# A change to a kernel

A Trainium2 kernel in Tile for eight cores. Each change is traced through the code before it is run; then its result is given, and at the end why.

## The inputs

From the reference program:

~~~python
kernel_name = 'mk_xattn_seq_d1_seqx_r4_c0a098'
~~~

The reference program's inputs, by name, type and shape, before any split over the cores:

~~~text
x: bfloat16 [2, 1024, 256]
ctx_768: bfloat16 [2, 154, 192]
L0_xattn_ln1_g: bfloat16 [256]
L0_xattn_ln1_b: bfloat16 [256]
L0_xattn_ln2_g: bfloat16 [256]
L0_xattn_ln2_b: bfloat16 [256]
L0_xattn_ln3_g: bfloat16 [256]
L0_xattn_ln3_b: bfloat16 [256]
L0_xattn_sa_wq: bfloat16 [256, 1024]
L0_xattn_sa_wk: bfloat16 [256, 1024]
L0_xattn_sa_wv: bfloat16 [256, 1024]
L0_xattn_sa_wo: bfloat16 [1024, 256]
L0_xattn_sa_bo: bfloat16 [256]
L0_xattn_ca_wq: bfloat16 [256, 1024]
L0_xattn_ca_wk: bfloat16 [192, 1024]
L0_xattn_ca_wv: bfloat16 [192, 1024]
L0_xattn_ca_wo: bfloat16 [1024, 256]
L0_xattn_ca_bo: bfloat16 [256]
L0_xattn_ff_w1: bfloat16 [256, 2048]
L0_xattn_ff_b1: bfloat16 [2048]
L0_xattn_ff_w2: bfloat16 [1024, 256]
L0_xattn_ff_b2: bfloat16 [256]
~~~

## The kernel

This version passes the check below.

~~~python
import contextlib
import functools
import concourse.bass as bass
from concourse import masks, mybir
from concourse.kernels.custom_comms.operand import DstId, remote_transfer
from concourse.libnrt import (
    TRN2_NUM_CORES_PER_NODE,
    PhysicalAddress,
    get_dma_mask_from_physical,
    logical_to_physical_core_id,
)
BF = mybir.dt.bfloat16
F32 = mybir.dt.float32
ACT = mybir.ActivationFunctionType
ALU = mybir.AluOpType
NODE = TRN2_NUM_CORES_PER_NODE
CHIP = [list(range(8))]
EPS = 1e-5
NH = 16
VW = 65
KW = 512
CW = KW + 2 * 4 * VW
XK = 2 * 154
XW = XK + 2 * 4 * VW
def input_shard_spec():
    return {
        "x": ("core_a", ("core_b", "hbm"), None),
        "ctx_768": ("core_a", None, None),
        "L0_xattn_ca_wk": (None, ("core_b", "hbm")),
        "L0_xattn_ca_wv": (None, ("core_b", "hbm")),
    }
@functools.cache
def phys_table(node):
    return tuple(logical_to_physical_core_id(lg, node, trn_type="TRN2") for lg in range(NODE))
@functools.cache
def routes(node, lg, targets):
    ps = phys_table(node)
    per = min(16, min(bin(get_dma_mask_from_physical(ps[lg], ps[t])).count("1") for t in targets)) // len(targets)
    taken, out = 0, []
    for t in targets:
        free = get_dma_mask_from_physical(ps[lg], ps[t]) & ~taken
        mine = [e for e in range(16) if free >> e & 1][:per]
        assert len(mine) == per
        m = sum(1 << e for e in mine)
        taken |= m
        out.append((t, m))
    return tuple(out)
def arms_n():
    return NODE if phys_table(0) == phys_table(1) else 4 * NODE
def send_to(node, lg, targets, src, dst_of):
    ps = phys_table(node)
    res = []
    for t, m in routes(node, lg, targets):
        pa = PhysicalAddress.from_phys(ps[t])
        dst, sem = dst_of(t)
        res.append(
            remote_transfer(
                dst_ids=[DstId(rid=pa.rid, pnc=pa.pnc)], dma_engine_mask=m, remote_sem=sem, src=src, dst=dst
            )
        )
    return res
def kernel(tc, ins, outs):
    nc = tc.nc
    I = {k.replace("L0_xattn_", ""): v for k, v in ins.items()}
    out = outs[0]
    SYNC = mybir.DependencyInfo(mybir.DependencyClass.Sync, mybir.DependencyReason.DATA)
    ENG = mybir.EngineType
    with (
        tc.sbuf_pool(name="const", bufs=1) as cp,
        tc.sbuf_pool(name="work", bufs=3) as wp,
        tc.psum_pool(name="psc", bufs=2) as pss,
        tc.psum_pool(name="psa", bufs=2) as psa,
        tc.psum_pool(name="psm", bufs=2) as psm,
        contextlib.ExitStack() as stack,
    ):
        x_sb = cp.tile([128, 2, 256], BF, name="x_sb")
        nc.sync.dma_start(out=x_sb[:], in_=I["x"].rearrange("o (t p) d -> p (o t) d", p=128))
        vec1 = cp.tile([4, 128], BF, name="vec1")
        for i, n in enumerate(("ln1_g", "ln1_b")):
            nc.scalar.dma_start(out=vec1[2 * i : 2 * i + 2, :], in_=I[n].rearrange("(a b) -> a b", b=128))
        wqkv = cp.tile([128, 3, 2, 1024], BF, name="wqkv")
        WQ = ("sa_wk", "sa_wq", "sa_wv")
        for lo, hi in ((0, 256), (256, 1024)):
            for j, n in enumerate(WQ):
                nc.sync.dma_start(out=wqkv[:, j, :, lo:hi], in_=I[n].rearrange("(k p) n -> p k n", p=128)[:, :, lo:hi])
        ctx_sb = cp.tile([77, 2, 192], BF, name="ctx_sb")
        cwk = cp.tile([96, 2, 256], BF, name="cwk")
        cwv = cp.tile([96, 2, 256], BF, name="cwv")
        nc.sync.dma_start(out=ctx_sb[:], in_=I["ctx_768"].rearrange("o (t p) d -> p (o t) d", p=77))
        nc.sync.dma_start(out=cwk[:], in_=I["ca_wk"].rearrange("(k p) n -> p k n", p=96))
        nc.sync.dma_start(out=cwv[:], in_=I["ca_wv"].rearrange("(k p) n -> p k n", p=96))
        vec2 = cp.tile([24, 128], BF, name="vec2")
        bo = cp.tile([128, 3, 256], BF, name="bo")
        wo = cp.tile([128, 8, 256], BF, name="wo")
        cwq = cp.tile([128, 2, 1024], BF, name="cwq")
        cwo = cp.tile([128, 8, 256], BF, name="cwo")
        w1 = cp.tile([128, 2, 2048], BF, name="w1")
        w2 = cp.tile([128, 8, 256], BF, name="w2")
        def late_loads(after):
            dmas = []
            for i, n in enumerate(("ln2_g", "ln2_b", "ln3_g", "ln3_b")):
                dmas.append((vec2[2 * i : 2 * i + 2, :], I[n].rearrange("(a b) -> a b", b=128)))
            dmas.append((vec2[8:24, :], I["ff_b1"].rearrange("(a b) -> a b", b=128)))
            for j, n in enumerate(("sa_bo", "ca_bo", "ff_b2")):
                dmas.append((bo[:, j], I[n][:].unsqueeze(0).to_broadcast([128, 256])))
            dmas += [
                (wo[:], I["sa_wo"].rearrange("(k p) n -> p k n", p=128)),
                (cwq[:], I["ca_wq"].rearrange("(k p) n -> p k n", p=128)),
                (cwo[:], I["ca_wo"].rearrange("(k p) n -> p k n", p=128)),
                (w1[:], I["ff_w1"].rearrange("(k p) n -> p k n", p=128)),
                (w2[:], I["ff_w2"].rearrange("(k p) n -> p k n", p=128)),
            ]
            for o, i in dmas:
                d = nc.sync.dma_start(out=o, in_=i)
                tc.add_manual_dep(d.ins, after.ins.name, SYNC, reason="after the exchange starts")
        warm = cp.tile([128, 512], BF, name="warm")
        nc.vector.memset(warm[:], 0.0)
        ident = cp.tile([128, 128], BF, name="ident")
        masks.make_identity(nc, ident[:])
        neghalf = cp.tile([128, 2], F32, name="neghalf")
        nc.gpsimd.memset(neghalf[:], -0.5)
        nc.scalar.preload_act_table(ACT.Exp)
        def ps1(shape, dt=F32):
            return psm.tile(shape, dt, tag="m", name="m")
        def heat(ap, n):
            for _ in range(n):
                nc.tensor.matmul(ap, lhsT=warm[:, 0:128], rhs=warm[:], start=True, stop=True, skip_group_check=True)
        def pacc():
            return psa.tile([128, 512], F32, tag="acc", name="acc")
        def psc():
            return pss.tile([128, 2, 512], F32, tag="sc", name="sc")
        vec1T = cp.tile([128, 4], F32, name="vec1T")
        vec2T = cp.tile([128, 24], F32, name="vec2T")
        def ln_stats(src, name):
            st = wp.tile([128, 6], F32, tag="st", name="st")
            nc.vector.bn_stats(out=st[:], in_=src)
            mv = wp.tile([128, 2], F32, tag="mv", name="mv")
            nc.vector.bn_aggr(out=mv[:], in_=st[:])
            ve = wp.tile([128, 1], F32, tag="ve", name="ve")
            nc.vector.tensor_scalar(out=ve[:], in0=mv[:, 1:2], scalar1=EPS, scalar2=None, op0=ALU.add)
            rs = wp.tile([128, 1], F32, tag="rs", name="rs")
            nc.gpsimd.tensor_tensor(out=rs[:], in0=ve[:], in1=neghalf[:, 0:1], op=ALU.pow)
            xh = wp.tile([128, 256], BF, tag="xh", name="xh")
            nc.vector.tensor_scalar(
                out=xh[:], in0=src, scalar1=mv[:, 0:1], scalar2=rs[:], op0=ALU.subtract, op1=ALU.mult
            )
            return xh
        def ln_stats2():
            mv = wp.tile([128, 2, 2], F32, tag="mv2", name="mv2")
            for t in range(2):
                st = wp.tile([128, 6], F32, tag="st", name="st")
                nc.vector.bn_stats(out=st[:], in_=x_sb[:, t])
                nc.vector.bn_aggr(out=mv[:, t], in_=st[:])
            ve = wp.tile([128, 2], F32, tag="ve2", name="ve2")
            nc.vector.tensor_scalar(out=ve[:], in0=mv[:, :, 1], scalar1=EPS, scalar2=None, op0=ALU.add)
            rs = wp.tile([128, 2], F32, tag="rs2", name="rs2")
            nc.gpsimd.tensor_tensor(out=rs[:], in0=ve[:], in1=neghalf[:], op=ALU.pow)
            res = []
            for t in range(2):
                xh = wp.tile([128, 256], BF, tag="xh", name="xh")
                nc.vector.tensor_scalar(out=xh[:], in0=x_sb[:, t], scalar1=mv[:, t, 0:1], scalar2=rs[:, t : t + 1],
                                        op0=ALU.subtract, op1=ALU.mult)
                res.append(xh)
            return res
        def ln_T(xh, g, b, hT, col, act=False):
            if act:
                tps = [ps1([128, 128], BF), psa.tile([128, 128], BF, tag="acc", name="acc")]
            else:
                tp = ps1([128, 2, 128], BF)
                tps = [tp[:, k] for k in range(2)]
            for k in range(2):
                nc.tensor.transpose(tps[k][:], xh[:, k * 128 : k * 128 + 128], ident[:])
            for k in range(2):
                o = hT[:, k, col : col + 128]
                if act and k:
                    nc.scalar.activation(out=o, in_=tps[k][:], func=ACT.Identity, scale=g[:, k : k + 1], bias=b[:, k : k + 1])
                else:
                    nc.vector.tensor_scalar(out=o, in0=tps[k][:], scalar1=g[:, k : k + 1], scalar2=b[:, k : k + 1],
                                            op0=ALU.mult, op1=ALU.add)
        qT = [cp.tile([128, 2, 256], BF, name=f"qT{c}") for c in range(4)]
        kv = [cp.tile([128, CW], BF, name=f"kv{c}") for c in range(4)]
        kvr = [[cp.tile([128, CW], BF, name=f"kvr{c}{i}") for i in range(3)] for c in range(4)]
        gath = [cp.tile([128, 7, 256], BF, name=f"gath{t}") for t in range(2)]
        hT = cp.tile([128, 2, 256], BF, name="hT")
        def kv_views(ap):
            kt = ap[:, 0:KW].rearrange("p (r n) -> p r n", r=2)
            va = ap[:, KW:CW].rearrange("p (t h e) -> p t h e", t=2, h=4)
            return kt, va
        for c in range(4):
            nc.gpsimd.memset(kv_views(kv[c])[1][:, :, :, 64:65], 1.0)
        kxo = cp.tile([128, XW], BF, name="kxo")
        kx = [cp.tile([128, XW], BF, name=f"kx{c}") for c in range(4)]
        def kx_views(ap):
            return (ap[:, 0:XK].rearrange("p (r n) -> p r n", r=2),
                    ap[0:77, XK:XW].rearrange("p (t h e) -> p t h e", t=2, h=4))
        def proj_k(c, j=0, dst=None, eng=None):
            kp = ps1([128, 2, 256]) if j == 0 else pacc()[:].rearrange("p (r n) -> p r n", r=2)
            for r in range(2):
                for k in range(2):
                    lo = c * 256 + r * 128
                    nc.tensor.matmul(kp[:, r], lhsT=wqkv[:, j, k, lo : lo + 128], rhs=hT[:, k],
                                     start=(k == 0), stop=(k == 1))
            if j == 0:
                nc.vector.tensor_copy(out=kv_views(kv[c])[0], in_=kp[:])
            elif c == 0:
                nc.scalar.copy(out=qT[c][:], in_=kp[:])
            else:
                nc.vector.tensor_copy(out=qT[c][:], in_=kp[:])
        def proj_v(c):
            va = kv_views(kv[c])[1]
            vp = ps1([128, 2, 256])
            for t in range(2):
                for k in range(2):
                    nc.tensor.matmul(vp[:, t], lhsT=hT[:, k, t * 128 : t * 128 + 128],
                                     rhs=wqkv[:, 2, k, c * 256 : c * 256 + 256], start=(k == 0), stop=(k == 1))
            src = vp[:].rearrange("p t (h e) -> p t h e", h=4)
            if c == 0:
                return nc.vector.tensor_copy(out=va[:, :, :, 0:64], in_=src)
            return nc.scalar.copy(out=va[:, :, :, 0:64], in_=src)
        ctxT = cp.tile([96, 2, 154], BF, name="ctxT")
        def f_vec2():
            vps = ps1([128, 24], BF)
            nc.tensor.transpose(vps[:], vec2[:], ident[0:24, 0:24])
            nc.vector.tensor_copy(out=vec2T[:], in_=vps[:])
        def f_ctxT():
            cps = ps1([96, 2, 2, 78], BF)
            for k in range(2):
                for t in range(2):
                    nc.tensor.transpose(cps[:, k, t, 0:77], ctx_sb[:, t, k * 96 : k * 96 + 96], ident[0:77, 0:77])
            nc.vector.tensor_copy(out=ctxT[:].rearrange("p k (t n) -> p k t n", t=2), in_=cps[:, :, :, 0:77])
        def f_k2():
            kp = ps1([128, 2, 154])
            for r in range(2):
                for k in range(2):
                    nc.tensor.matmul(kp[:, r], lhsT=cwk[:, k, r * 128 : r * 128 + 128],
                                     rhs=ctxT[:, k], start=(k == 0), stop=(k == 1))
            nc.vector.tensor_copy(out=kx_views(kxo)[0], in_=kp[:])
        def f_v2():
            vp = ps1([77, 2, 256])
            for t in range(2):
                for k in range(2):
                    nc.tensor.matmul(vp[:, t], lhsT=ctxT[:, k, t * 77 : t * 77 + 77], rhs=cwv[:, k],
                                     start=(k == 0), stop=(k == 1))
            nc.vector.tensor_copy(out=kx_views(kxo)[1][:, :, :, 0:64], in_=vp[:].rearrange("p t (h e) -> p t h e", h=4))
        class Chunk:
            def __init__(self, qsel, ksel, vsel, part, oT, c):
                self.q, self.k, self.v, self.part, self.oT, self.c = qsel, ksel, vsel, part, oT, c
                self.acc = None
                self.pts = {}
            def qk(self, u, items):
                n = len(items)
                part = self.part
                sc = psc()
                for s, (r, kt) in enumerate(items):
                    for hh in range(2):
                        lo = hh * 64
                        nc.tensor.matmul(sc[0:part, hh, s * 128 : s * 128 + 128],
                                         lhsT=self.k(r, kt)[lo : lo + 64], rhs=self.q(r)[lo : lo + 64],
                                         start=True, stop=True)
                pt = wp.tile([128, 2, 512], BF, tag="pt", name="pt", bufs=12)
                nc.scalar.activation(out=pt[0:part], in_=sc[0:part], func=ACT.Exp, scale=0.125)
                self.pts[u] = (pt, items)
            def pv(self, u, last=False):
                first = self.acc is None
                if first:
                    self.acc = pacc()
                pt, items = self.pts.pop(u)
                for s, (r, kt) in enumerate(items):
                    for hh in range(2):
                        idx = r * 2 + hh
                        nc.tensor.matmul(self.acc[:, idx * VW : idx * VW + VW],
                                         lhsT=pt[0 : self.part, hh, s * 128 : s * 128 + 128], rhs=self.v(r, kt, hh),
                                         start=first, stop=last and s >= len(items) - 2, skip_group_check=True)
                        first = False
            def norm(self):
                a = self.acc[:, 0 : 4 * VW].rearrange("p (h e) -> p h e", e=VW)
                rr = wp.tile([128, 4], F32, tag="r", name="r")
                nc.vector.reciprocal(out=rr[:], in_=a[:, :, 64])
                self.o = wp.tile([128, 256], BF, tag="o", name="o")
                nc.vector.tensor_tensor(
                    out=self.o[:].rearrange("p (h e) -> p h e", e=64), in0=a[:, :, 0:64],
                    in1=rr[:].unsqueeze(2).to_broadcast([128, 4, 64]), op=ALU.mult,
                )
            def trans(self):
                tp = ps1([128, 2, 128], BF)
                for j in range(2):
                    nc.tensor.transpose(tp[:, j], self.o[:, j * 128 : j * 128 + 128], ident[:])
                nc.vector.tensor_copy(out=self.oT[:, 2 * self.c : 2 * self.c + 2], in_=tp[:])
        def self_chunk(t, c, oT):
            def src(kt):
                return kv_views(kv[c][:] if kt < 2 else kvr[c][kt // 2 - 1][:])
            return Chunk(
                lambda r: qT[c][:, r, t * 128 : t * 128 + 128],
                lambda r, kt: src(kt)[0][:, r, (kt % 2) * 128 : (kt % 2) * 128 + 128],
                lambda r, kt, hh: src(kt)[1][:, kt % 2, r * 2 + hh],
                128, oT, c,
            )
        def cross_chunk(c, q2T, oT):
            return Chunk(
                lambda r: q2T[:, 2 * c + r],
                lambda r, kt: kx_views(kx[c])[0][:, r, kt * 77 : kt * 77 + 77],
                lambda r, kt, hh: kx_views(kx[c])[1][:, kt, 2 * r + hh],
                77, oT, c,
            )
        ops = {}
        def out_proj_a(key, oT, w, n=6):
            ops[key] = ps1([128, 256])
            for j in range(n):
                nc.tensor.matmul(ops[key][:], lhsT=oT[:, j], rhs=w[:, j], start=(j == 0), stop=False)
        def out_proj_b(key, oT, w, res, dst, n=6):
            ps = ops.pop(key)
            for j in range(n, 8):
                nc.tensor.matmul(ps[:], lhsT=oT[:, j], rhs=w[:, j], start=False, stop=(j == 7))
            nc.vector.tensor_tensor(out=dst, in0=ps[:], in1=res, op=ALU.add)
        def T(shape, dt, name):
            return [cp.tile(shape, dt, name=f"{name}{t}") for t in range(2)]
        xb, x1, x1b, x2, x2b = (T([128, 256], F32, n) for n in ("xb", "x1", "x1b", "x2", "x2b"))
        oT, oT2, q2T, fT = (T([128, 8, 128], BF, n) for n in ("oT", "oT2", "q2T", "fT"))
        h2T, h3T = (T([128, 2, 128], BF, n) for n in ("h2T", "h3T"))
        y = T([128, 256], BF, "y")
        ge = [[cp.tile([128, 512], F32, name=f"ge{t}{g}") for g in range(2)] for t in range(2)]
        def p_out1a(t):
            nc.gpsimd.tensor_tensor(out=xb[t][:], in0=x_sb[:, t], in1=bo[:, 0], op=ALU.add)
            out_proj_a((1, t), oT[t], wo)
        def p_out1b(t):
            out_proj_b((1, t), oT[t], wo, xb[t][:], x1[t][:])
        xh2, xh3 = {}, {}
        def p_ln2a(t):
            xh2[t] = ln_stats(x1[t][:], "2")
            nc.gpsimd.tensor_tensor(out=x1b[t][:], in0=x1[t][:], in1=bo[:, 1], op=ALU.add)
        def p_ln2b(t):
            ln_T(xh2[t], vec2T[:, 0:2], vec2T[:, 2:4], h2T[t], 0, act=t == 1)
        qps = {}
        def p_q2h(t, g, n):
            qps[t, g] = ps1([128, 4, 128])
            heat(qps[t, g][:].rearrange("p a b -> p (a b)"), n)
        def p_q2(t, g):
            qp = qps[t, g] if (t, g) in qps else ps1([128, 4, 128])
            for j in range(4):
                for k in range(2):
                    nc.tensor.matmul(qp[:, j], lhsT=cwq[:, k, (4 * g + j) * 128 : (4 * g + j) * 128 + 128],
                                     rhs=h2T[t][:, k], start=(k == 0), stop=(k == 1))
            if t:
                nc.scalar.copy(out=q2T[t][:, 4 * g : 4 * g + 4], in_=qp[:])
            else:
                nc.vector.tensor_copy(out=q2T[t][:, 4 * g : 4 * g + 4], in_=qp[:])
        def p_out2a(t):
            out_proj_a((2, t), oT2[t], cwo)
        def p_out2b(t):
            out_proj_b((2, t), oT2[t], cwo, x1b[t][:], x2[t][:])
        def p_ln3a(t):
            xh3[t] = ln_stats(x2[t][:], "3")
            nc.gpsimd.tensor_tensor(out=x2b[t][:], in0=x2[t][:], in1=bo[:, 2], op=ALU.add)
        def p_ln3b(t):
            ln_T(xh3[t], vec2T[:, 4:6], vec2T[:, 6:8], h3T[t], 0, act=t == 1)
        fps = {}
        def p_gate(t, g):
            ps = pacc()
            for j in range(4):
                m = 4 * g + j
                for k in range(2):
                    nc.tensor.matmul(ps[:, j * 128 : j * 128 + 128], lhsT=w1[:, k, 1024 + m * 128 : 1152 + m * 128],
                                     rhs=h3T[t][:, k], start=(k == 0), stop=(k == 1))
            for j in range(4):
                m = 4 * g + j
                nc.scalar.activation(out=ge[t][g][:, j * 128 : j * 128 + 128], in_=ps[:, j * 128 : j * 128 + 128],
                                     func=ACT.Gelu, bias=vec2T[:, 16 + m : 17 + m])
        def p_a(t, g):
            if t not in fps:
                fps[t] = psc()
            for j in range(4):
                m = 4 * g + j
                ps = fps[t][:, g, j * 128 : j * 128 + 128]
                for k in range(2):
                    nc.tensor.matmul(ps, lhsT=w1[:, k, m * 128 : m * 128 + 128], rhs=h3T[t][:, k],
                                     start=(k == 0), stop=(k == 1))
            for j in range(4):
                m = 4 * g + j
                nc.vector.scalar_tensor_tensor(out=fT[t][:, m], in0=fps[t][:, g, j * 128 : j * 128 + 128],
                                               scalar=vec2T[:, 8 + m : 9 + m], in1=ge[t][g][:, j * 128 : j * 128 + 128],
                                               op0=ALU.add, op1=ALU.mult)
        def p_ff2(t):
            ps = ps1([128, 256])
            for m in range(8):
                nc.tensor.matmul(ps[:], lhsT=fT[t][:, m], rhs=w2[:, m], start=(m == 0), stop=(m == 7))
            nc.vector.tensor_tensor(out=y[t][:], in0=ps[:], in1=x2b[t][:], op=ALU.add)
        LOC = [(r, kt) for kt in range(2) for r in range(2)]
        REM = [[(r, kt) for kt in (2 * i, 2 * i + 1) for r in range(2)] for i in (2, 1, 3)]
        S = {(t, c): self_chunk(t, c, oT[t]) for t in range(2) for c in range(4)}
        X = {(t, c): cross_chunk(c, q2T[t], oT2[t]) for t in range(2) for c in range(4)}
        cc = stack.enter_context(
            tc.collective(replica_groups=CHIP, shared_outs=[k[:] for k in sum(kvr, []) + kx + gath], sems=12)
        )
        CH = [(t, c) for t in range(2) for c in range(4)]
        order = tc.manual_schedule(engines={ENG.PE, ENG.Activation})
        with order:
            wps = psc()
            heat(wps[:, 0], 9)
            vps = ps1([128, 4], BF)
            nc.tensor.transpose(vps[:], vec1[:], ident[0:4, 0:4])
            nc.vector.tensor_copy(out=vec1T[:], in_=vps[:])
            xh = ln_stats2()
            nc.gpsimd.memset(kxo[:], 1.0)
            ln_T(xh[0], vec1T[:, 0:2], vec1T[:, 2:4], hT, 0, act=True)
            ln_T(xh[1], vec1T[:, 0:2], vec1T[:, 2:4], hT, 128, act=True)
            gate = None
            pend = []
            for c in range(4):
                for part in range(3):
                    if part == 0:
                        proj_k(c)
                    elif part == 1:
                        proj_k(c, 1)
                    else:
                        g = proj_v(c)
                        if c == 3:
                            gate = g
                        pend += [(0, c), (1, c)]
                    if part != 1 and (c or part == 2) and part != 2 and pend:
                        k = pend.pop(0)
                        S[k].qk(0, LOC)
                    elif part == 2 and c and pend:
                        k = pend.pop(0)
                        S[k].qk(0, LOC)
            f_ctxT()
            for k, f in zip(pend, (f_k2, f_v2)):
                S[k].qk(0, LOC)
                f()
            assert len(pend) == 2
            S[CH[0]].pv(0)
            S[CH[1]].pv(0)
        late_loads(gate)
        for arm in tc.SwitchCoreId([ENG.Pool], n=arms_n()):
            lg, node = arm.logical, arm.node_id_4 & 1
            me = lg % 4
            def own(c):
                if c < 4:
                    to = {lg ^ 1: (kvr[c][0][:], cc.sems[5 + c].sem), lg ^ 2: (kvr[c][1][:], cc.sems[c].sem)}
                else:
                    to = {t: (kx[me][:], cc.sems[9 if t != lg ^ 2 else 4].sem) for t in (lg, lg ^ 1, lg ^ 2)}
                cc.remote_dma_fused(send_to(node, lg, tuple(to), kv[c][:] if c < 4 else kxo[:], to.get))
            def forward(c):
                src = kvr[c][1] if c < 4 else kx[me ^ 2]
                dst = kvr[c][2] if c < 4 else src
                cc.wait_inc(cc.sems[c], 8 if c < 4 else 5, acquire=[src[:]])
                cc.remote_dma_fused(send_to(node, lg, (lg ^ 1,), src[:], lambda t: (dst[:], cc.sems[5 + c].sem)))
            for f, c in ((own, 0), (own, 1), (own, 2), (forward, 0), (own, 3), (forward, 1), (own, 4), (forward, 2),
                         (forward, 3), (forward, 4)):
                f(c)
        for c in range(4):
            cc.wait_inc(cc.sems[5 + c], 24, acquire=[kvr[c][0][:], kvr[c][2][:]])
        cc.wait_inc(cc.sems[9], 26, acquire=[k[:] for k in kx])
        fill1 = [None, lambda: p_out1a(0), lambda: p_out1b(0), lambda: p_ln2a(0), None, lambda: p_ln2b(0),
                 lambda: p_q2(0, 0), lambda: p_q2(0, 1)]
        fills = {(3, 2): [f_vec2], (4, 2): fill1}
        with tc.manual_schedule(engines={ENG.PE, ENG.Activation}):
            units = [(i, u) for i in range(8) for u in (1, 2, 3)]
            queue = []
            trans = []
            def finish_unit(i):
                n, u = units[i]
                ch = S[CH[n]]
                if u == 2 and 0 < n < 7:
                    S[CH[n + 1]].pv(0)
                ch.pv(u, last=(u == 3))
                if u == 3:
                    ch.norm()
                    trans.append((i + 1, ch))
                while trans and trans[0][0] <= i:
                    trans.pop(0)[1].trans()
            for i, (n, u) in enumerate(units):
                S[CH[n]].qk(u, REM[u - 1])
                queue += fills.pop((n, u), [])
                if i >= 2:
                    finish_unit(i - 2)
                if queue:
                    f = queue.pop(0)
                    if f:
                        f()
            assert not queue
            finish_unit(len(units) - 2)
            X[0, 0].qk(0, LOC)
            finish_unit(len(units) - 1)
            X[0, 1].qk(0, LOC)
            def cross_done(t, c):
                X[t, c].pv(0, last=True)
                X[t, c].norm()
            p_out1a(1)
            cross_done(0, 0)
            trans.pop(0)[1].trans()
            assert not trans
            X[0, 2].qk(0, LOC)
            p_out1b(1)
            p_ln2a(1)
            cross_done(0, 1)
            X[0, 0].trans()
            X[0, 3].qk(0, LOC)
            cross_done(0, 2)
            X[0, 1].trans()
            cross_done(0, 3)
            p_q2h(1, 0, 2)
            p_ln2b(1)
            p_q2(1, 0)
            X[0, 2].trans()
            X[1, 0].qk(0, LOC)
            p_q2(1, 1)
            X[0, 3].trans()
            X[1, 1].qk(0, LOC)
            p_out2a(0)
            p_out2b(0)
            p_ln3a(0)
            cross_done(1, 0)
            X[1, 2].qk(0, LOC)
            cross_done(1, 1)
            X[1, 0].trans()
            X[1, 3].qk(0, LOC)
            X[1, 1].trans()
            cross_done(1, 2)
            p_ln3b(0)
            X[1, 2].trans()
            p_out2a(1)
            cross_done(1, 3)
            p_gate(0, 0)
            X[1, 3].trans()
            p_out2b(1)
            p_ln3a(1)
            p_gate(0, 1)
            p_a(0, 0)
            p_a(0, 1)
            p_ln3b(1)
            p_gate(1, 0)
            p_gate(1, 1)
            p_ff2(0)
            p_a(1, 0)
            p_a(1, 1)
            p_ff2(1)
        for arm in tc.SwitchCoreId([ENG.Pool, ENG.SP], n=arms_n()):
            lg, node = arm.logical, arm.node_id_4 & 1
            r, root = lg % 8, lg - lg % 8
            if r:
                for t in range(2):
                    cc.remote_dma_fused(
                        send_to(node, lg, (root,), y[t][:], lambda _: (gath[t][:, r - 1], cc.sems[10 + t].sem))
                    )
            else:
                cc.wait_entry_barrier(synchronizes=[gath[t][:] for t in range(2)])
                for t in range(2):
                    cc.wait_inc(cc.sems[10 + t], 3 * 16 + 4 * 8, acquire=[gath[t][:]])
                for t in range(2):
                    o = out.rearrange("b (c t p) d -> t p (b c) d", t=2, p=128)[t]
                    nc.sync.dma_start(out=o[:, 0], in_=y[t][:])
                    nc.sync.dma_start(out=o[:, 1:8], in_=gath[t][:])
~~~

## The check

Each version is built for the chip and then run in the instruction-level simulator with its race detector on. The run must end, and the outputs must be finite and agree with the reference within bounds. A version can fail by a data race, a semaphore race, a deadlock, NaN or inf, wrong values, a read of memory that it has not written, or a refusal by the build. The simulator fills memory that was never written with NaN and refuses most reads of bytes that still belong to an earlier tile. Tile gives a tile its slot at its first write; tiles of one tag take their slots in the order in which the code first writes them, while other ready work may be reordered; a deadlock over slots is found when the kernel is built.

## Change 1, to the kernel above

~~~diff
--- before.py
+++ after.py
@@ -68,9 +68,9 @@
     with (
         tc.sbuf_pool(name="const", bufs=1) as cp,
         tc.sbuf_pool(name="work", bufs=3) as wp,
-        tc.psum_pool(name="psc", bufs=2) as pss,
-        tc.psum_pool(name="psa", bufs=2) as psa,
-        tc.psum_pool(name="psm", bufs=2) as psm,
+        tc.psum_pool(name="psc", bufs=3) as pss,
+        tc.psum_pool(name="psa", bufs=1) as psa,
+        tc.psum_pool(name="psm", bufs=1) as psm,
         contextlib.ExitStack() as stack,
     ):
         x_sb = cp.tile([128, 2, 256], BF, name="x_sb")
@@ -136,9 +136,9 @@
             nc.vector.bn_stats(out=st[:], in_=src)
             mv = wp.tile([128, 2], F32, tag="mv", name="mv")
             nc.vector.bn_aggr(out=mv[:], in_=st[:])
+            rs = wp.tile([128, 1], F32, tag="rs", name="rs")
             ve = wp.tile([128, 1], F32, tag="ve", name="ve")
             nc.vector.tensor_scalar(out=ve[:], in0=mv[:, 1:2], scalar1=EPS, scalar2=None, op0=ALU.add)
-            rs = wp.tile([128, 1], F32, tag="rs", name="rs")
             nc.gpsimd.tensor_tensor(out=rs[:], in0=ve[:], in1=neghalf[:, 0:1], op=ALU.pow)
             xh = wp.tile([128, 256], BF, tag="xh", name="xh")
             nc.vector.tensor_scalar(
@@ -151,9 +151,9 @@
                 st = wp.tile([128, 6], F32, tag="st", name="st")
                 nc.vector.bn_stats(out=st[:], in_=x_sb[:, t])
                 nc.vector.bn_aggr(out=mv[:, t], in_=st[:])
+            rs = wp.tile([128, 2], F32, tag="rs2", name="rs2")
             ve = wp.tile([128, 2], F32, tag="ve2", name="ve2")
             nc.vector.tensor_scalar(out=ve[:], in0=mv[:, :, 1], scalar1=EPS, scalar2=None, op0=ALU.add)
-            rs = wp.tile([128, 2], F32, tag="rs2", name="rs2")
             nc.gpsimd.tensor_tensor(out=rs[:], in0=ve[:], in1=neghalf[:], op=ALU.pow)
             res = []
             for t in range(2):
@@ -162,20 +162,20 @@
                                         op0=ALU.subtract, op1=ALU.mult)
                 res.append(xh)
             return res
-        def ln_T(xh, g, b, hT, col, act=False):
-            if act:
-                tps = [ps1([128, 128], BF), psa.tile([128, 128], BF, tag="acc", name="acc")]
+        def ln_T(xh, g, b, hT, col, pool=None, act=()):
+            if act == (1,):
+                tps = [ps1([128, 128], BF)[:], psa.tile([128, 128], BF, tag="acc", name="acc")[:]]
             else:
-                tp = ps1([128, 2, 128], BF)
+                tp = pool or ps1([128, 2, 128], BF)
                 tps = [tp[:, k] for k in range(2)]
             for k in range(2):
-                nc.tensor.transpose(tps[k][:], xh[:, k * 128 : k * 128 + 128], ident[:])
+                nc.tensor.transpose(tps[k], xh[:, k * 128 : k * 128 + 128], ident[:])
             for k in range(2):
                 o = hT[:, k, col : col + 128]
-                if act and k:
-                    nc.scalar.activation(out=o, in_=tps[k][:], func=ACT.Identity, scale=g[:, k : k + 1], bias=b[:, k : k + 1])
+                if k in act:
+                    nc.scalar.activation(out=o, in_=tps[k], func=ACT.Identity, scale=g[:, k : k + 1], bias=b[:, k : k + 1])
                 else:
-                    nc.vector.tensor_scalar(out=o, in0=tps[k][:], scalar1=g[:, k : k + 1], scalar2=b[:, k : k + 1],
+                    nc.vector.tensor_scalar(out=o, in0=tps[k], scalar1=g[:, k : k + 1], scalar2=b[:, k : k + 1],
                                             op0=ALU.mult, op1=ALU.add)
         qT = [cp.tile([128, 2, 256], BF, name=f"qT{c}") for c in range(4)]
         kv = [cp.tile([128, CW], BF, name=f"kv{c}") for c in range(4)]
@@ -208,12 +208,12 @@
                 nc.vector.tensor_copy(out=qT[c][:], in_=kp[:])
         def proj_v(c):
             va = kv_views(kv[c])[1]
-            vp = ps1([128, 2, 256])
+            vp = psc()[:, 0].rearrange("p (t n) -> p t n", t=2)
             for t in range(2):
                 for k in range(2):
                     nc.tensor.matmul(vp[:, t], lhsT=hT[:, k, t * 128 : t * 128 + 128],
                                      rhs=wqkv[:, 2, k, c * 256 : c * 256 + 256], start=(k == 0), stop=(k == 1))
-            src = vp[:].rearrange("p t (h e) -> p t h e", h=4)
+            src = vp.rearrange("p t (h e) -> p t h e", h=4)
             if c == 0:
                 return nc.vector.tensor_copy(out=va[:, :, :, 0:64], in_=src)
             return nc.scalar.copy(out=va[:, :, :, 0:64], in_=src)
@@ -304,14 +304,14 @@
             )
         ops = {}
         def out_proj_a(key, oT, w, n=6):
-            ops[key] = ps1([128, 256])
+            ops[key] = psc()[:, 0, 0:256] if key[1] else ps1([128, 256])[:]
             for j in range(n):
-                nc.tensor.matmul(ops[key][:], lhsT=oT[:, j], rhs=w[:, j], start=(j == 0), stop=False)
+                nc.tensor.matmul(ops[key], lhsT=oT[:, j], rhs=w[:, j], start=(j == 0), stop=False)
         def out_proj_b(key, oT, w, res, dst, n=6):
             ps = ops.pop(key)
             for j in range(n, 8):
-                nc.tensor.matmul(ps[:], lhsT=oT[:, j], rhs=w[:, j], start=False, stop=(j == 7))
-            nc.vector.tensor_tensor(out=dst, in0=ps[:], in1=res, op=ALU.add)
+                nc.tensor.matmul(ps, lhsT=oT[:, j], rhs=w[:, j], start=False, stop=(j == 7))
+            nc.vector.tensor_tensor(out=dst, in0=ps, in1=res, op=ALU.add)
         def T(shape, dt, name):
             return [cp.tile(shape, dt, name=f"{name}{t}") for t in range(2)]
         xb, x1, x1b, x2, x2b = (T([128, 256], F32, n) for n in ("xb", "x1", "x1b", "x2", "x2b"))
@@ -329,21 +329,23 @@
             xh2[t] = ln_stats(x1[t][:], "2")
             nc.gpsimd.tensor_tensor(out=x1b[t][:], in0=x1[t][:], in1=bo[:, 1], op=ALU.add)
         def p_ln2b(t):
-            ln_T(xh2[t], vec2T[:, 0:2], vec2T[:, 2:4], h2T[t], 0, act=t == 1)
-        qps = {}
-        def p_q2h(t, g, n):
-            qps[t, g] = ps1([128, 4, 128])
-            heat(qps[t, g][:].rearrange("p a b -> p (a b)"), n)
-        def p_q2(t, g):
-            qp = qps[t, g] if (t, g) in qps else ps1([128, 4, 128])
-            for j in range(4):
-                for k in range(2):
-                    nc.tensor.matmul(qp[:, j], lhsT=cwq[:, k, (4 * g + j) * 128 : (4 * g + j) * 128 + 128],
-                                     rhs=h2T[t][:, k], start=(k == 0), stop=(k == 1))
-            if t:
-                nc.scalar.copy(out=q2T[t][:, 4 * g : 4 * g + 4], in_=qp[:])
-            else:
-                nc.vector.tensor_copy(out=q2T[t][:, 4 * g : 4 * g + 4], in_=qp[:])
+            ln_T(xh2[t], vec2T[:, 0:2], vec2T[:, 2:4], h2T[t], 0, act=(1,) if t else ())
+        def p_q2(t, g, heats=0):
+            qp = psc()[:, 0] if t and g == 0 else ps1([128, 512])[:]
+            heat(qp, heats)
+            def mms():
+                for j in range(4):
+                    for k in range(2):
+                        nc.tensor.matmul(qp[:, j * 128 : j * 128 + 128],
+                                         lhsT=cwq[:, k, (4 * g + j) * 128 : (4 * g + j) * 128 + 128],
+                                         rhs=h2T[t][:, k], start=(k == 0), stop=(k == 1))
+                o = q2T[t][:, 4 * g : 4 * g + 4]
+                src = qp.rearrange("p (j n) -> p j n", j=4)
+                if t and g == 0:
+                    nc.scalar.copy(out=o, in_=src)
+                else:
+                    nc.vector.tensor_copy(out=o, in_=src)
+            return mms
         def p_out2a(t):
             out_proj_a((2, t), oT2[t], cwo)
         def p_out2b(t):
@@ -352,33 +354,43 @@
             xh3[t] = ln_stats(x2[t][:], "3")
             nc.gpsimd.tensor_tensor(out=x2b[t][:], in0=x2[t][:], in1=bo[:, 2], op=ALU.add)
         def p_ln3b(t):
-            ln_T(xh3[t], vec2T[:, 4:6], vec2T[:, 6:8], h3T[t], 0, act=t == 1)
+            ln_T(xh3[t], vec2T[:, 4:6], vec2T[:, 6:8], h3T[t], 0, act=(1,) if t else ())
         fps = {}
-        def p_gate(t, g):
-            ps = pacc()
-            for j in range(4):
-                m = 4 * g + j
-                for k in range(2):
-                    nc.tensor.matmul(ps[:, j * 128 : j * 128 + 128], lhsT=w1[:, k, 1024 + m * 128 : 1152 + m * 128],
-                                     rhs=h3T[t][:, k], start=(k == 0), stop=(k == 1))
-            for j in range(4):
-                m = 4 * g + j
-                nc.scalar.activation(out=ge[t][g][:, j * 128 : j * 128 + 128], in_=ps[:, j * 128 : j * 128 + 128],
-                                     func=ACT.Gelu, bias=vec2T[:, 16 + m : 17 + m])
-        def p_a(t, g):
-            if t not in fps:
-                fps[t] = psc()
-            for j in range(4):
-                m = 4 * g + j
-                ps = fps[t][:, g, j * 128 : j * 128 + 128]
-                for k in range(2):
-                    nc.tensor.matmul(ps, lhsT=w1[:, k, m * 128 : m * 128 + 128], rhs=h3T[t][:, k],
-                                     start=(k == 0), stop=(k == 1))
-            for j in range(4):
-                m = 4 * g + j
-                nc.vector.scalar_tensor_tensor(out=fT[t][:, m], in0=fps[t][:, g, j * 128 : j * 128 + 128],
-                                               scalar=vec2T[:, 8 + m : 9 + m], in1=ge[t][g][:, j * 128 : j * 128 + 128],
-                                               op0=ALU.add, op1=ALU.mult)
+        def p_gate(t, g, heats=0):
+            if t:
+                ps = psc()[:, 0]
+            else:
+                if (t, 1) not in fps:
+                    fps[t, 1] = psc()
+                ps = fps[t, 1][:, g]
+            heat(ps, heats)
+            def mms():
+                for j in range(4):
+                    m = 4 * g + j
+                    for k in range(2):
+                        nc.tensor.matmul(ps[:, j * 128 : j * 128 + 128], lhsT=w1[:, k, 1024 + m * 128 : 1152 + m * 128],
+                                         rhs=h3T[t][:, k], start=(k == 0), stop=(k == 1))
+            def gelu():
+                for j in range(4):
+                    m = 4 * g + j
+                    nc.scalar.activation(out=ge[t][g][:, j * 128 : j * 128 + 128], in_=ps[:, j * 128 : j * 128 + 128],
+                                         func=ACT.Gelu, bias=vec2T[:, 16 + m : 17 + m])
+            return mms, gelu
+        def p_a(t):
+            ps = psc()
+            for g in range(2):
+                for j in range(4):
+                    m = 4 * g + j
+                    for k in range(2):
+                        nc.tensor.matmul(ps[:, g, j * 128 : j * 128 + 128], lhsT=w1[:, k, m * 128 : m * 128 + 128],
+                                         rhs=h3T[t][:, k], start=(k == 0), stop=(k == 1))
+            def mul():
+                for m in range(8):
+                    g, j = divmod(m, 4)
+                    nc.vector.scalar_tensor_tensor(out=fT[t][:, m], in0=ps[:, g, j * 128 : j * 128 + 128],
+                                                   scalar=vec2T[:, 8 + m : 9 + m], in1=ge[t][g][:, j * 128 : j * 128 + 128],
+                                                   op0=ALU.add, op1=ALU.mult)
+            return mul
         def p_ff2(t):
             ps = ps1([128, 256])
             for m in range(8):
@@ -401,34 +413,24 @@
             nc.vector.tensor_copy(out=vec1T[:], in_=vps[:])
             xh = ln_stats2()
             nc.gpsimd.memset(kxo[:], 1.0)
-            ln_T(xh[0], vec1T[:, 0:2], vec1T[:, 2:4], hT, 0, act=True)
-            ln_T(xh[1], vec1T[:, 0:2], vec1T[:, 2:4], hT, 128, act=True)
-            gate = None
-            pend = []
+            ln_T(xh[0], vec1T[:, 0:2], vec1T[:, 2:4], hT, 0)
+            ln_T(xh[1], vec1T[:, 0:2], vec1T[:, 2:4], hT, 128, act=(0, 1),
+                 pool=psa.tile([128, 2, 128], BF, tag="acc", name="acc"))
+            def pair(c):
+                for t in range(2):
+                    S[t, c].qk(0, LOC)
             for c in range(4):
-                for part in range(3):
-                    if part == 0:
-                        proj_k(c)
-                    elif part == 1:
-                        proj_k(c, 1)
-                    else:
-                        g = proj_v(c)
-                        if c == 3:
-                            gate = g
-                        pend += [(0, c), (1, c)]
-                    if part != 1 and (c or part == 2) and part != 2 and pend:
-                        k = pend.pop(0)
-                        S[k].qk(0, LOC)
-                    elif part == 2 and c and pend:
-                        k = pend.pop(0)
-                        S[k].qk(0, LOC)
-            f_ctxT()
-            for k, f in zip(pend, (f_k2, f_v2)):
-                S[k].qk(0, LOC)
-                f()
-            assert len(pend) == 2
-            S[CH[0]].pv(0)
-            S[CH[1]].pv(0)
+                if c == 0:
+                    proj_k(0)
+                proj_k(c, 1)
+                gate = proj_v(c)
+                if c < 3:
+                    proj_k(c + 1)
+                else:
+                    f_ctxT()
+                    f_k2()
+                pair(c)
+            f_v2()
         late_loads(gate)
         for arm in tc.SwitchCoreId([ENG.Pool], n=arms_n()):
             lg, node = arm.logical, arm.node_id_4 & 1
@@ -450,90 +452,103 @@
         for c in range(4):
             cc.wait_inc(cc.sems[5 + c], 24, acquire=[kvr[c][0][:], kvr[c][2][:]])
         cc.wait_inc(cc.sems[9], 26, acquire=[k[:] for k in kx])
-        fill1 = [None, lambda: p_out1a(0), lambda: p_out1b(0), lambda: p_ln2a(0), None, lambda: p_ln2b(0),
-                 lambda: p_q2(0, 0), lambda: p_q2(0, 1)]
-        fills = {(3, 2): [f_vec2], (4, 2): fill1}
         with tc.manual_schedule(engines={ENG.PE, ENG.Activation}):
-            units = [(i, u) for i in range(8) for u in (1, 2, 3)]
-            queue = []
-            trans = []
-            def finish_unit(i):
-                n, u = units[i]
-                ch = S[CH[n]]
-                if u == 2 and 0 < n < 7:
-                    S[CH[n + 1]].pv(0)
-                ch.pv(u, last=(u == 3))
-                if u == 3:
-                    ch.norm()
-                    trans.append((i + 1, ch))
-                while trans and trans[0][0] <= i:
-                    trans.pop(0)[1].trans()
-            for i, (n, u) in enumerate(units):
-                S[CH[n]].qk(u, REM[u - 1])
-                queue += fills.pop((n, u), [])
-                if i >= 2:
-                    finish_unit(i - 2)
+            order = [(0, c) for c in range(4)] + [(1, c) for c in range(3)] + [("x", c) for c in range(4)] + [(1, 3)]
+            chunk = {k: X[0, k[1]] if k[0] == "x" else S[k] for k in order}
+            units, pvs = [], []
+            for k in order:
+                us = (0,) if k[0] == "x" else (1, 2, 3)
+                if k[0] != "x":
+                    pvs.append((k, 0, len(units), False))
+                for u in us:
+                    pvs.append((k, u, len(units), u == us[-1]))
+                    units.append((k, u))
+            fills = {
+                (0, 2): [f_vec2],
+                (0, 3): [None, lambda: p_out1a(0), lambda: (p_out1b(0), p_ln2a(0)), None, lambda: p_ln2b(0),
+                         lambda: p_q2(0, 0)(), lambda: p_q2(0, 1)()],
+                ("x", 3): [None, lambda: p_out2a(0), lambda: (p_out2b(0), p_ln3a(0))],
+            }
+            queue, trans = [], []
+            def batch(avail):
+                ready = trans[:]
+                trans.clear()
+                for ch, _ in ready:
+                    ch.trans()
+                while pvs and pvs[0][2] <= avail:
+                    k, u, _, last = pvs.pop(0)
+                    chunk[k].pv(u, last=last)
+                    if last:
+                        chunk[k].norm()
+                        trans.append((chunk[k], k))
+                        break
+                for _, k in ready:
+                    queue.extend(fills.pop(k, []))
                 if queue:
                     f = queue.pop(0)
                     if f:
                         f()
-            assert not queue
-            finish_unit(len(units) - 2)
-            X[0, 0].qk(0, LOC)
-            finish_unit(len(units) - 1)
-            X[0, 1].qk(0, LOC)
-            def cross_done(t, c):
-                X[t, c].pv(0, last=True)
-                X[t, c].norm()
+            for i in range(0, len(units), 2):
+                for k, u in units[i : i + 2]:
+                    chunk[k].qk(u, LOC if k[0] == "x" else REM[u - 1])
+                batch(i)
+                if len([p for p in pvs if p[2] <= i]) > 2:
+                    batch(i)
+            while pvs:
+                batch(len(units))
+            assert not fills, fills
             p_out1a(1)
-            cross_done(0, 0)
-            trans.pop(0)[1].trans()
-            assert not trans
-            X[0, 2].qk(0, LOC)
+            trans.pop(0)[0].trans()
             p_out1b(1)
             p_ln2a(1)
-            cross_done(0, 1)
-            X[0, 0].trans()
-            X[0, 3].qk(0, LOC)
-            cross_done(0, 2)
-            X[0, 1].trans()
-            cross_done(0, 3)
-            p_q2h(1, 0, 2)
+            for f in queue:
+                if f:
+                    f()
+            p_ln3b(0)
+            gs = [p_gate(0, g) for g in range(2)]
+            for mms, _ in gs:
+                mms()
+            for _, gelu in gs:
+                gelu()
+            mul = p_a(0)
+            mul()
+            q20 = p_q2(1, 0, 2)
             p_ln2b(1)
-            p_q2(1, 0)
-            X[0, 2].trans()
+            q20()
+            p_q2(1, 1)()
+            nc.scalar.preload_act_table(ACT.Exp)
+            p_ff2(0)
+            def cross_done(c):
+                X[1, c].pv(0, last=True)
+                X[1, c].norm()
             X[1, 0].qk(0, LOC)
-            p_q2(1, 1)
-            X[0, 3].trans()
             X[1, 1].qk(0, LOC)
-            p_out2a(0)
-            p_out2b(0)
-            p_ln3a(0)
-            cross_done(1, 0)
+            cross_done(0)
             X[1, 2].qk(0, LOC)
-            cross_done(1, 1)
             X[1, 0].trans()
+            cross_done(1)
             X[1, 3].qk(0, LOC)
+            nc.scalar.preload_act_table(ACT.Gelu)
             X[1, 1].trans()
-            cross_done(1, 2)
-            p_ln3b(0)
+            cross_done(2)
             X[1, 2].trans()
             p_out2a(1)
-            cross_done(1, 3)
-            p_gate(0, 0)
+            cross_done(3)
             X[1, 3].trans()
             p_out2b(1)
             p_ln3a(1)
-            p_gate(0, 1)
-            p_a(0, 0)
-            p_a(0, 1)
+            g0 = p_gate(1, 0, 6)
             p_ln3b(1)
-            p_gate(1, 0)
-            p_gate(1, 1)
-            p_ff2(0)
-            p_a(1, 0)
-            p_a(1, 1)
+            g0[0]()
+            g0[1]()
+            g1 = p_gate(1, 1)
+            g1[0]()
+            g1[1]()
+            p_a(1)()
             p_ff2(1)
+        for t in range(2):
+            o = out.rearrange("b (c t p) d -> t p (b c) d", t=2, p=128)[t]
+            nc.scalar.dma_start(out=o[:, 0], in_=y[t][:])
         for arm in tc.SwitchCoreId([ENG.Pool, ENG.SP], n=arms_n()):
             lg, node = arm.logical, arm.node_id_4 & 1
             r, root = lg % 8, lg - lg % 8
@@ -548,5 +563,4 @@
                     cc.wait_inc(cc.sems[10 + t], 3 * 16 + 4 * 8, acquire=[gath[t][:]])
                 for t in range(2):
                     o = out.rearrange("b (c t p) d -> t p (b c) d", t=2, p=128)[t]
-                    nc.sync.dma_start(out=o[:, 0], in_=y[t][:])
                     nc.sync.dma_start(out=o[:, 1:8], in_=gath[t][:])
~~~

### Trace

1. Diff in order.
   - PSUM pools: `psc` 2→3, `psa` 2→1, `psm` 2→1.
   - `ln_stats`, `ln_stats2`: the `rs` `tile()` call moves above `ve`.
   - `ln_T`: `pool` argument, `act` becomes a tuple, `tps` holds access patterns.
   - `proj_v` and the t=1 output projections move to `psc`.
   - `p_q2`, `p_gate`, `p_a`: return closures; `p_gate` and the t=1, g=0 `p_q2` use another PSUM tag.
   - Start phase: new order, no `pv` inside it.
   - Middle phase: new `order`, `units`, `pvs`, `fills`, `batch`; `X[0, c]` units enter the list.
   - Tail: two table preloads; local output write moves to the ACT queue, on every core.

2. PSUM space. A `psc` tile is 2 × 512 × 4 = 4096 bytes, two banks. 3 × 2 + 1 + 1 = 8 banks, and the Trainium skill's PSUM page gives 8 banks per partition. It fits exactly.

3. `rs` before `ve`. A slot is given at the first write, and `rs` is still first written by `nc.gpsimd.tensor_tensor` after `ve`. Nothing alters.

4. Start phase with one `psm` slot. PE order: `vps`, `ln_T` t=0 tile, `proj_k(0)`, `proj_k(1)` and so on, then `f_ctxT`, `f_k2`, `f_v2`. Each tile is evacuated by a vector instruction before the next tile's first write in code, and none stays open across another. In `psa`, the `ln_T` t=1 tile is read by two activations, then `proj_k(c, 1)` tiles are copied out one at a time. The copy into `qT[c]` precedes `pair(c)`, and `proj_k(c)` precedes it too. `psc`: `proj_v` and two `qk` tiles per c, each drained by a copy or Exp. No cycle.

5. `kxo`: memset to 1.0 precedes `f_k2` and `f_v2`, which overwrite the key part and columns 0:64. The sends come afterwards, and the semaphore counts of the exchange are untouched. Closed.

6. `units` by hand. Seven self chunks of 3 units give 0 to 20: (0,0) 0-2, (0,1) 3-5, (0,2) 6-8, (0,3) 9-11, (1,0) 12-14, (1,1) 15-17, (1,2) 18-20. Then `("x", 0)` is 21, `("x", 1)` 22, `("x", 2)` 23, `("x", 3)` 24, and (1,3) is 25-27. Each self chunk's `pvs` carry (first, first, first+1, first+2 last).

7. `pt` has 12 slots. Eight LOC tiles remain from the start phase.
   - i=0: units 0, 1 make 10; `batch(0)` pops two, leaving 8.
   - i=2: 10 again; two popped, the second is last for (0,0), leaving 8.
   - i=4: 10; `pv` at 3, 3, 4 leaves 7.
   - i=6: 9; `pv` at 5 is last for (0,1), leaving 8; backlog at ≤6 is two entries, not more than 2.
   - i=8: 10; all four of (0,2), leaving 6.
   
   The peak is 10, below 12. No slot deadlock here.

8. Continuing `batch`, for the fills.
   - i=10: `trans` of (0,2), so `f_vec2` runs; (0,3) pops 9, 9, 10.
   - i=12: (0,3) pops 11, last; backlog 2, no second batch.
   - i=14: `trans` of (0,3), which puts the seven fill entries in `queue`; the first, `None`, is popped. (1,0) completes.
   - i=16: `p_out1a(0)`; (1,1) pops 15, 15, 16.
   - i=18: `p_out1b(0), p_ln2a(0)`; (1,1) pops 17; backlog 2, no second batch.
   
   The open `psm` tile of `p_out1a(0)` spans i=16 to i=18. Does a `trans` want the single slot in between? At i=16 no chunk became last, so `ready` is empty at i=18. Closed.

9. i=20: the loop first issues units 20 and 21, before `batch(20)`:
   `chunk[k].qk(u, LOC if k[0] == "x" else REM[u - 1])`. Unit 21 is `X[0, 0]`, whose moving operand is `lambda r: q2T[:, 2 * c + r]`, that is `q2T[0][:, 0]` and `[:, 1]`. Who has written `q2T[0]` by then? The only writers are `p_q2(0, 0)()` and `p_q2(0, 1)()`, the sixth and seventh queue entries. Up to here the queue has given three entries: `None`, `p_out1a(0)`, and the pair at i=18.

10. Is an extra batch missed? The extra call needs `len([p for p in pvs if p[2] <= i]) > 2`. After the normal batch the backlogs are 0 at i=14, 0 at i=16 (the next is 17), 2 at i=18. None fires. So at i=20 `batch(20)` pops the second `None`, at i=22 `p_ln2b(0)`, at i=24 `p_q2(0, 0)`, at i=26 `p_q2(0, 1)`.

11. The other cross units. i=22 issues `X[0, 1]` and `X[0, 2]`, i=24 issues `X[0, 3]` before its batch. `p_q2(0, 0)` writes columns 0 to 3 (chunks 0 and 1) only in the i=24 batch; `p_q2(0, 1)` writes 4 to 7 at i=26. All four chunks therefore read `q2T[0]` before its first write.

12. Can scheduling mend it? PE and ACT are under `manual_schedule`, so the `qk` matmuls stay ahead of the `p_q2` matmuls. Dependencies follow code order too, so the later copy into `q2T[0]` becomes a write after the read, not a producer. `T(...)` makes `q2T` in `cp` with no memset, and no other line writes it. The tile has not even received its slot when the matmul reads it. The read is of never-written memory on every core.

13. Remaining places, briefly.
    - End of the loop: i=26 has backlog `x3` at 24 plus 25, 25, 26, so a second batch runs; then `batch(28)` finishes (1,3) and queues the ("x",3) fills. `assert not fills` holds.
    - `p_out2a(0)` takes `psm` only after the `trans` of (1,3), and `p_out2b(0)` is the next queue entry, so no cycle.
    - Tail `psc`: `fps[0, 1]`, `p_a(0)` and `p_q2(1, 0)` fit three slots, with `gelu` and `mul` issued in time.
    - `p_ln2b(1)` needs `psa`, free after the last `norm`.
    - Output: `o[:, 0]` and `o[:, 1:8]` are disjoint slices. Whether `out` is private to each core is not printed; the verdict does not need it.

14. Weighing. The tight PSUM pools close, and the slot counts hold. The cross query is certain to be read before written, since the fill queue advances one entry per batch and is three entries late at unit 21. That is a read of unwritten memory, which should be met as such, ahead of any NaN reaching an output; a refusal while building is the lesser possibility, since the tile has no slot at the read.

Verdict before the run: it reads memory that it has not written, or goes out of bounds (chance of passing: 4 in 100).

### Result

The version read memory that it had not written, or went out of bounds.

~~~text
concourse.bass_interp.WorkerFailure: Worker process crashed during simulation: 1 (exit code 1), 2 (exit code 1), 3 (exit code 1), 4 (exit code 1)
Worker 1 raised RuntimeError: Attempt to read data for sbuf tensor q2T0_193 (id: 67) accessed memory that's uninitialized
(The other workers' errors are in this exception's `raised`, and on stderr.)
~~~

## Trying a fix

Steps 9 to 11 found it: `q2T0_193`, uninitialized on worker 1, is `q2T[0]`, read by `X[0, 0]` at unit 21 before `p_q2(0, 0)`. Both projections must be issued by the batches at 18 and 20; compressing the fill list keeps the new `order` and its tail.

~~~diff
--- before.py
+++ after.py
@@ -466,5 +466,5 @@
             fills = {
                 (0, 2): [f_vec2],
-                (0, 3): [None, lambda: p_out1a(0), lambda: (p_out1b(0), p_ln2a(0)), None, lambda: p_ln2b(0),
+                (0, 3): [lambda: (p_out1a(0), p_out1b(0), p_ln2a(0)), lambda: p_ln2b(0),
                          lambda: p_q2(0, 0)(), lambda: p_q2(0, 1)()],
                 ("x", 3): [None, lambda: p_out2a(0), lambda: (p_out2b(0), p_ln3a(0))],
~~~

The fills now run at i=14, 16, 18 and 20, so `q2T[0]` columns 0 to 3 precede unit 21 and columns 4 to 7 precede unit 23. `p_out1a(0)` and `p_out1b(0)` share one batch, because the `trans` of (1,0) at i=16 needs the single `psm` slot. The `pt` counts stay as traced. What remains is a fault hidden in the tail or in the output write made on every core. Chance of passing: 82 in 100.

The patched version passed the check.

The pass confirms that releasing both projections before the cross chunks that read them is enough in the simulator; the patched version was not run on a chip. The patch cures the fault without changing `order`. It gives up both `None` gaps and the spacing between `p_out1a(0)` and `p_out1b(0)`. Moving the cross chunks behind `(1, 3)` would not be enough alone: `X[0, 0]` would become unit 24, still issued before the batch at i=24 that releases `p_q2(0, 0)`. `assert not fills` would need mending too: `("x", 3)` would never be among the `ready` chunks, so its fills would never be queued.

## Why change 1 failed

A matmul's operand must have its producer earlier in code order: a copy issued later is ordered after the read and cannot supply it, and the manual schedule keeps PE's instructions in that order. The rule comes from the code and message. By the code a chip's output would be wrong too: queries never written flow through `oT2[0]` into `y`.

In the original kernel every cross chunk came after the loop of self chunks, and `assert not queue` stood before the first one's `qk`, so both projections had been issued by then.

The trace in hindsight. Step 9 decided it, with step 10 ruling out an extra `batch`; the recounted units, queue positions, backlogs and `pt` peak of 10 all hold.

One statement in step 12, "has not even received its slot when the matmul reads it", follows the check's rule that a slot comes at the first write, but the run does not test it: the message shows only that the tensor had been placed by the time the simulator read it. This also settles step 14's "refusal while building": the kernel was built.

The first result left the later places of step 13 unconfirmed by a run, though the kernel was built, so `assert not fills` held and no deadlock over slots was found. The patched version keeps them and passed, so the second `batch` at i=26, the tail and the output write on the ACT queue hold in the check. Whether `out` is private to each core stays unprinted.

To carry over. When a software-pipelined loop gains units whose operand comes from a fill queue, count the trip at which the queue releases each producer and compare it with the trip that issues the first consumer, noting which is issued first within a trip.
